# A change to a kernel

A Trainium2 kernel in raw Bass. Each change is traced through the code before it is run; then its result is given, and at the end why.

## The inputs

From the reference program:

~~~python
kernel_name = 'mk_gnn_resnorm_d2_gnn_r8_2e002e'
~~~

The reference program's inputs, by name, type and shape:

~~~text
x: float32 [12500, 64]
src: int32 [200000]
dst: int32 [200000]
edge_attr_64: float32 [200000, 64]
edge_weight1: float32 [200000, 1]
L0_gnn_W: float32 [64, 64]
L0_gnn_b: float32 [64]
L0_gnn_eps: float32 []
L1_gnn_W1: float32 [129, 64]
L1_gnn_b1: float32 [64]
L1_gnn_W2: float32 [64, 64]
L1_gnn_b2: float32 [64]
~~~

## The kernel

This version passes the check below.

~~~python
from contextlib import ExitStack
import concourse.bass as bass
from concourse import mybir
F32 = mybir.dt.float32
I32 = mybir.dt.int32
ALU = mybir.AluOpType
ACT = mybir.ActivationFunctionType
AX = mybir.AxisListType
P = 128
D = 64
N = 12500
E = 200000
TILES = 8
GROUP = P * TILES
RING = 7
TURNS = -(-E // (GROUP * RING))
GROUPS = TURNS * RING
E_PAD = GROUPS * GROUP
WIN = 96
BLK = 7
BATCH = P * BLK
BATCHES = -(-N // BATCH)
N_PAD = BATCHES * BATCH
COLS = N_PAD + WIN
HALF = GROUPS // 2
LN_EPS = 1e-5
ZERO_COLS = 790
STEPS = 5
assert HALF <= P and N < N_PAD and COLS % ZERO_COLS == 0 and TURNS < 2 ** STEPS and BATCHES <= WIN
def last_user(u, m):
    return (u - 2, m + 1) if u >= 2 else (RING - 1 - (RING - 1 - u) % 2, m)
def build(nc, x, src, dst, ea, ew, W, b, eps, W1, b1, W2, b2, out):
    ctx = ExitStack()
    with ctx:
        def sb(name, shape, dt=F32):
            return ctx.enter_context(nc.sbuf_tensor(name, shape, dt))
        def ps(name, cols):
            return ctx.enter_context(nc.psum_tensor(name, [P, cols], F32))
        def sem(name):
            return ctx.enter_context(nc.semaphore(name))
        def ring_sem(name):
            return [sem(f"{name}{u}") for u in range(RING)]
        A_dram = nc.dram_tensor("A_dram", (N_PAD, D), F32).ap()
        B_dram = nc.dram_tensor("B_dram", (COLS, D), F32).ap()
        x1_dram = nc.dram_tensor("x1_dram", (N_PAD, D), F32).ap()
        ident = sb("ident", [P, P])
        iota_i = sb("iota_i", [P, WIN], I32)
        window = sb("window", [P, WIN])
        ones = sb("ones", [P, P])
        zeros = sb("zeros", [P, ZERO_COLS])
        W_in = sb("W_in", [D, D])
        WT65 = sb("WT65", [D + 1, D])
        W1AB = sb("W1AB", [D + 1, 2 * D])
        W2_65 = sb("W2_65", [D + 1, D])
        w_edge = sb("w_edge", [P, D])
        eps_in = sb("eps_in", [D, 1])
        one_eps = sb("one_eps", [D, 1])
        ln_eps = sb("ln_eps", [P, 1])
        dst_i = sb("dst_i", [P, GROUPS, TILES], I32)
        dst_rel = sb("dst_rel", [P, GROUPS, TILES])
        low_g = sb("low_g", [HALF, 2])
        high_g = sb("high_g", [HALF, 2])
        diag = sb("diag", [HALF, 4, HALF])
        low_all = sb("low_all", [P, GROUPS])
        span = sb("span", [P, GROUPS])
        span_max = sb("span_max", [P, 1])
        low_i = sb("low_i", [P, GROUPS], I32)
        span_i = sb("span_i", [P, 1], I32)
        low_behind = sb("low_behind", [P, 2, TURNS + 2 ** (STEPS - 1)])
        batch_end = sb("batch_end", [P, BATCHES])
        is_final = sb("is_final", [P, TURNS, BATCHES])
        n_final = sb("n_final", [P, TURNS])
        final_i = sb("final_i", [P, TURNS + 1], I32)
        sum0 = sb("sum0", [D, COLS])
        sum1 = sb("sum1", [D + 1, COLS])
        idx = sb("idx", [P, RING, TILES], I32)
        attr = sb("attr", [P, RING, TILES * D])
        gat = sb("gat", [P, RING, TILES * D])
        msg = sb("msg", [P, RING, TILES, D + 1])
        hot = sb("hot", [P, RING, TILES, WIN])
        ew_t = sb("ew_t", [P, RING, TILES])
        B_win = sb("B_win", [WIN, RING, D])
        hotT = attr[0:WIN, 0:4, :].rearrange("p (w h) (j q) -> p w (h j) q", w=2, q=P)
        edge_term = attr[:, 4:6, :].rearrange("p w (j d) -> p w j d", d=D)
        dst_rows = hot.ap().rearrange("p u j q -> p (u j q)")[0:HALF, 0:2 * GROUP].rearrange(
            "p (h e) -> p h e", h=2).bitcast(I32)
        x_b = sb("x_b", [P, BLK, D])
        hT = sb("hT", [D + 1, BLK, P])
        y = sb("y", [P, BLK, D])
        stats = sb("stats", [P, BLK, 6])
        mean_var = sb("mean_var", [P, BLK, 2])
        std = sb("std", [P, BLK])
        rstd = sb("rstd", [P, BLK])
        x1_b = sb("x1_b", [P, BLK, D])
        x1T = sb("x1T", [D + 1, BLK, P])
        A_b = sb("A_b", [P, BLK, D])
        B_b = sb("B_b", [P, BLK, D])
        sum_ps = [ps(f"sum_ps{w}", 512) for w in range(2)]
        z_ps = [ps(f"z_ps{w}", 512) for w in range(2)]
        wide_ps = [ps(f"wide_ps{w}", 1024) for w in range(2)]
        waits_carried = sem("waits_carried")
        weights_in = sem("weights_in")
        rows_in = sem("rows_in")
        dst_in = sem("dst_in")
        ident_made = sem("ident_made")
        zeros_made = sem("zeros_made")
        dve_setup = sem("dve_setup")
        pe_setup = sem("pe_setup")
        sums_cleared = sem("sums_cleared")
        windows_known = sem("windows_known")
        window_moved = sem("window_moved")
        idx_in = ring_sem("idx_in")
        gathered = ring_sem("gathered")
        hot_made = ring_sem("hot_made")
        added = ring_sem("added")
        msg_made = ring_sem("msg_made")
        seg_done = ring_sem("seg_done")
        sum_kept = ring_sem("sum_kept")
        attr_in = ring_sem("attr_in")
        ew_in = ring_sem("ew_in")
        B_in = ring_sem("B_in")
        hot_turned = ring_sem("hot_turned")
        hotT_made = ring_sem("hotT_made")
        B_spread = ring_sem("B_spread")
        term_made = ring_sem("term_made")
        term_added = ring_sem("term_added")
        res_in = sem("res_in")
        hT_made = sem("hT_made")
        proj_done = sem("proj_done")
        y_made = sem("y_made")
        stats_made = sem("stats_made")
        var_made = sem("var_made")
        std_made = sem("std_made")
        rstd_made = sem("rstd_made")
        norm_made = sem("norm_made")
        norm_out = sem("norm_out")
        x_turned = sem("x_turned")
        x1_turned = sem("x1_turned")
        x1T_made = sem("x1T_made")
        AB_done = sem("AB_done")
        AB_copied = sem("AB_copied")
        A_out = sem("A_out")
        B_out = sem("B_out")
        dst_v = dst.rearrange("(g p j) -> p g j", p=P, j=TILES)
        def edges(t, u):
            return (t * RING + u) * GROUP
        def src_v(t, u):
            return src[bass.ds(edges(t, u), GROUP)].rearrange("(p j) -> p j", p=P)
        def ea_v(t, u):
            return ea[bass.ds(edges(t, u), GROUP), :].rearrange("(p j) d -> p (j d)", p=P)
        def ew_v(t, u):
            return ew[bass.ds(edges(t, u), GROUP), :].rearrange("(p j) o -> p (j o)", p=P)
        def batch_v(dram, s):
            return dram[bass.ds(s * BATCH, BATCH), :].rearrange("(p c) d -> p c d", p=P)
        def cols_v(sums, s):
            return sums[:, bass.ds(s * BATCH, BATCH)].rearrange("k (p c) -> k c p", p=P)
        def passes(eng):
            eng.wait_ge(windows_known, 1)
            return eng.snap(eng.value_load(span_i[0:1, 0:1], min_val=0, max_val=N_PAD - 1) // WIN + 1,
                            min_val=1, max_val=COLS // WIN)
        def window_start(eng, k, t, u):
            low = eng.value_load(low_i[0:1, bass.ds(t * RING + u, 1)], min_val=0, max_val=N_PAD - 1)
            start = start_regs[eng.engine]
            eng.reg_mov(start, low + k * WIN)
            eng.reg_alu(start, start, N_PAD, op=ALU.min)
            return eng.snap(start, min_val=0, max_val=N_PAD)
        start_regs = {eng.engine: eng.alloc_register("window_start") for eng in (nc.sync, nc.vector)}
        def carry_wait(eng):
            eng.sem_inc(waits_carried, 1)
        def first_credit(eng, *rings):
            for ring in rings:
                for u in range(RING):
                    eng.sem_inc(ring[u], 1)
        def turn_no(eng, k, t):
            return eng.snap(k * TURNS + t + 1)
        def each_turn(eng, layer, n_pass, body, batch, after_pass=None):
            with eng.Fori(0, n_pass) as k:
                with eng.Fori(0, TURNS) as t:
                    own = turn_no(eng, k, t)
                    m = turn_no(eng, k + n_pass, t) if layer else own
                    body(k, t, m, own)
                    last = k + 1 >= n_pass
                    before = eng.value_load(final_i[0:1, bass.ds(t, 1)], min_val=0, max_val=BATCHES)
                    after = eng.value_load(final_i[0:1, bass.ds(t + 1, 1)], min_val=0, max_val=BATCHES)
                    first = eng.snap(before * last, min_val=0, max_val=BATCHES)
                    end = eng.snap(after * last, min_val=0, max_val=BATCHES)
                    with eng.If(end > first):
                        with eng.Fori(first, end) as s:
                            batch(s, s + layer * BATCHES, m)
                        carry_wait(eng)
                if after_pass:
                    after_pass(k)
        block = ctx.enter_context(nc.Block())
        @block.sync
        def _(sp):
            def load_groups0(k):
                with sp.Fori(0, TURNS) as t:
                    m = turn_no(sp, k, t)
                    for u in range(RING):
                        sp.wait_ge(added[u], m)
                        sp.dma_start(idx[:, u, :], src_v(t, u)).then_inc(idx_in[u], 16)
                        sp.dma_start(attr[:, u, :], ea_v(t, u)).then_inc(attr_in[u], 16)
            load_groups0(0)
            n_pass = passes(sp)
            with sp.If(n_pass > 1):
                with sp.Fori(1, n_pass) as k:
                    load_groups0(k)
                carry_wait(sp)
            for u in range(RING):
                sp.wait_ge(added[u], n_pass * TURNS + 1)
            carry_wait(sp)
            with sp.Fori(0, n_pass) as k:
                with sp.Fori(0, TURNS) as t:
                    own = turn_no(sp, k, t)
                    for u in range(RING):
                        sp.wait_ge(term_added[u], own)
                        sp.dma_start(idx[:, u, :], src_v(t, u)).then_inc(idx_in[u], 16)
                        sp.wait_ge(term_made[u], own)
                        sp.dma_start(ew_t[:, u, :], ew_v(t, u)).then_inc(ew_in[u], 16)
                        start = window_start(sp, k, t, u)
                        sp.wait_ge(B_out, 16 * (BATCHES + 1))
                        sp.wait_ge(B_spread[u], own)
                        sp.dma_start(B_win[:, u, :], B_dram[bass.ds(start, WIN), :]).then_inc(B_in[u], 16)
        @block.gpsimd
        def _(pool):
            pool.memset(ident[:], 0.0).then_inc(ident_made, 1)
            pool.iota(iota_i[:], pattern=[[1, WIN]], base=0, channel_multiplier=0).then_inc(ident_made, 1)
            pool.wait_ge(ident_made, 2)
            pool.affine_select(out=ident[:], in_=ident[:], compare_op=ALU.not_equal, fill=1.0, base=0,
                               pattern=[[-1, P]], channel_multiplier=1).then_inc(ident_made, 1)
            def gather_pass(table, k):
                with pool.Fori(0, TURNS) as t:
                    m = turn_no(pool, k, t)
                    for u in range(RING):
                        pool.wait_ge(idx_in[u], m * 16)
                        pool.wait_ge(msg_made[u], m)
                        carry_wait(pool)
                        for j in range(TILES):
                            pool.indirect_dma_start(
                                out=gat[:, u, j * D:(j + 1) * D], out_offset=None, in_=table[:, :],
                                in_offset=bass.IndirectOffsetOnAxis(ap=idx[:, u, j:j + 1], axis=0),
                            ).then_inc(gathered[u], 16)
            gather_pass(x, 0)
            n_pass = passes(pool)
            with pool.If(n_pass > 1):
                with pool.Fori(1, n_pass) as k:
                    gather_pass(x, k)
                carry_wait(pool)
            pool.wait_ge(A_out, 16 * BATCHES)
            with pool.Fori(0, n_pass) as k:
                gather_pass(A_dram, k + n_pass)
        @block.scalar
        def _(act):
            first_credit(act, msg_made, hotT_made)
            act.dma_start(dst_rows, dst.rearrange("(h p e) -> p h e", h=2, p=HALF)).then_inc(rows_in, 16)
            act.wait_ge(zeros_made, 1)
            act.dma_start(sum0.ap().rearrange("p (r c) -> p r c", c=ZERO_COLS),
                          zeros[0:D, :].unsqueeze(1).to_broadcast([D, COLS // ZERO_COLS, ZERO_COLS])
                          ).then_inc(sums_cleared, 16)
            act.dma_start(dst_i[:], dst_v).then_inc(dst_in, 16)
            act.dma_start(eps_in[:], eps.to_broadcast([D, 1])).then_inc(weights_in, 16)
            act.dma_start(W_in[:], W).then_inc(weights_in, 16)
            act.dma_start(WT65[D:D + 1, :], b).then_inc(weights_in, 16)
            act.dma_start(W1AB[0:D, 0:D], W1[0:D, :]).then_inc(weights_in, 16)
            act.dma_start(W1AB[0:D, D:2 * D], W1[D:2 * D, :]).then_inc(weights_in, 16)
            act.dma_start(W1AB[D:D + 1, 0:D], b1).then_inc(weights_in, 16)
            act.dma_start(W1AB[D:D + 1, D:2 * D], zeros[0:1, 0:D]).then_inc(weights_in, 16)
            act.dma_start(W2_65[0:D, :], W2).then_inc(weights_in, 16)
            act.dma_start(W2_65[D:D + 1, :], b2).then_inc(weights_in, 16)
            act.dma_start(w_edge[:], W1[2 * D:2 * D + 1, :].to_broadcast([P, D])).then_inc(weights_in, 16)
            act.dma_start(B_dram[N_PAD:COLS, :], zeros[0:WIN, 0:D]).then_inc(B_out, 16)
            act.dma_start(sum1.ap().rearrange("p (r c) -> p r c", c=ZERO_COLS),
                          zeros[0:D + 1, :].unsqueeze(1).to_broadcast([D + 1, COLS // ZERO_COLS, ZERO_COLS])
                          ).then_inc(sums_cleared, 16)
            def relu(m, u):
                act.wait_ge(added[u], m + 1)
                act.wait_ge(seg_done[u], m)
                act.activation(msg[:, u, :, 0:D], gat[:, u, :].rearrange("p (j d) -> p j d", d=D),
                               ACT.Relu).then_inc(msg_made[u], 1)
            def root(c):
                act.wait_ge(var_made, c + 1)
                act.activation(std[:], mean_var[:, :, 1], ACT.Sqrt, bias=ln_eps[:, 0:1]).then_inc(std_made, 1)
            def turn0(k, t, m, own):
                for u in range(RING):
                    relu(m, u)
            def batch0(s, c, m):
                act.dma_start(x_b[:], batch_v(x, s)).then_inc(res_in, 16)
                root(c)
                act.wait_ge(norm_made, c + 1)
                act.dma_start(batch_v(x1_dram, s), x1_b[:]).then_inc(norm_out, 16)
                act.wait_ge(x1_turned, s + 1)
                act.activation(x1T[0:D], wide_ps[1][0:D, 0:BATCH].rearrange("k (c p) -> k c p", p=P),
                               ACT.Copy).then_inc(x1T_made, 1)
                act.wait_ge(AB_done, s + 1)
                AB = wide_ps[0][:, 0:BATCH].rearrange("p (c d) -> p c d", d=2 * D)
                act.activation(A_b[:], AB[:, :, 0:D], ACT.Copy).then_inc(AB_copied, 1)
                act.activation(B_b[:], AB[:, :, D:2 * D], ACT.Copy).then_inc(AB_copied, 1)
                act.wait_ge(AB_copied, s * 2 + 2)
                act.dma_start(batch_v(A_dram, s), A_b[:]).then_inc(A_out, 16)
                act.dma_start(batch_v(B_dram, s), B_b[:]).then_inc(B_out, 16)
                act.wait_ge(norm_out, c * 16 + 16)
                act.wait_ge(A_out, s * 16 + 16)
                act.wait_ge(B_out, s * 16 + 32)
            n_pass = passes(act)
            each_turn(act, 0, n_pass, turn0, batch0)
            def copy_turned(own, u):
                act.wait_ge(hot_turned[u], own + 1)
                v, c = last_user(u, own)
                act.wait_ge(B_spread[v], c)
                act.activation(hotT[:, u % 2], wide_ps[u % 2][0:WIN].rearrange("p (j q) -> p j q", q=P),
                               ACT.Copy).then_inc(hotT_made[u], 1)
            def turn1(k, t, m, own):
                copy_turned(own, 0)
                for u in range(RING):
                    if u + 1 < RING:
                        copy_turned(own, u + 1)
                    relu(m, u)
            def batch1(s, c, m):
                act.dma_start(x_b[:], batch_v(x1_dram, s)).then_inc(res_in, 16)
                act.wait_ge(sum_kept[RING - 1], m + 1)
                act.activation(hT[:], cols_v(sum1, s), ACT.Copy).then_inc(hT_made, 1)
                root(c)
                act.wait_ge(norm_made, c + 1)
                act.dma_start(batch_v(out, s), x1_b[:]).then_inc(norm_out, 16)
                act.wait_ge(norm_out, c * 16 + 16)
            each_turn(act, 1, n_pass, turn1, batch1)
            act.wait_ge(norm_out, 16 * 2 * BATCHES)
        @block.tensor
        def _(pe):
            first_credit(pe, seg_done, hot_turned, B_spread)
            pe.wait_ge(ident_made, 3)
            pe.wait_ge(dve_setup, 3)
            for h in range(2):
                pe.matmul(sum_ps[h][:, 0:HALF], ones[0:HALF, :], diag[:, h, :], start=True, stop=True)
                mm = pe.matmul(z_ps[h][:, 0:HALF], ones[0:HALF, :], diag[:, 2 + h, :], start=True, stop=True)
            mm.then_inc(pe_setup, 1)
            pe.wait_ge(weights_in, 16 * 10)
            pe.transpose(wide_ps[0][0:D, 0:D], W_in[:], ident[0:D, 0:D]).then_inc(pe_setup, 1)
            def segment_sums(m, u, rows):
                pe.wait_ge(msg_made[u], m + 1)
                pe.wait_ge(hot_made[u], m + 1)
                v, c = last_user(u, m)
                pe.wait_ge(sum_kept[v], c)
                for j in range(TILES):
                    mm = pe.matmul(sum_ps[u % 2][0:rows, 0:WIN], msg[:, u, j, 0:rows], hot[:, u, j, :],
                                   start=(j == 0), stop=(j == TILES - 1))
                mm.then_inc(seg_done[u], 1)
            def project(c, weights):
                pe.wait_ge(hT_made, c + 1)
                for r in range(BLK):
                    mm = pe.matmul(z_ps[0][:, r * D:(r + 1) * D], hT[:, r, :], weights[:], start=True, stop=True)
                mm.then_inc(proj_done, 1)
            def turn0(k, t, m, own):
                for u in range(RING):
                    segment_sums(m, u, D)
            def batch0(s, c, m):
                pe.wait_ge(res_in, s * 16 + 16)
                carry_wait(pe)
                for r in range(BLK):
                    mm = pe.transpose(wide_ps[0][0:D, r * P:(r + 1) * P], x_b[:, r, :], ident[:])
                mm.then_inc(x_turned, 1)
                project(c, WT65)
                pe.wait_ge(norm_made, c + 1)
                carry_wait(pe)
                for r in range(BLK):
                    mm = pe.transpose(wide_ps[1][0:D, r * P:(r + 1) * P], x1_b[:, r, :], ident[:])
                mm.then_inc(x1_turned, 1)
                pe.wait_ge(x1T_made, s + 1)
                for r in range(BLK):
                    mm = pe.matmul(wide_ps[0][:, r * P:(r + 1) * P], x1T[:, r, :], W1AB[:], start=True, stop=True)
                mm.then_inc(AB_done, 1)
            pe.wait_ge(windows_known, 1)
            n_pass = passes(pe)
            each_turn(pe, 0, n_pass, turn0, batch0)
            pe.wait_ge(AB_copied, 2 * BATCHES)
            def turn_hot(m, own, u):
                pe.wait_ge(hot_made[u], m + 1)
                v, c = last_user(u, own)
                pe.wait_ge(hotT_made[v], c)
                for j in range(TILES):
                    mm = pe.transpose(wide_ps[u % 2][0:WIN, j * P:(j + 1) * P], hot[:, u, j, :], ident[:])
                mm.then_inc(hot_turned[u], 1)
            def spread_B(m, own, u):
                pe.wait_ge(hotT_made[u], own + 1)
                pe.wait_ge(B_in[u], own * 16)
                v, c = last_user(u, m)
                pe.wait_ge(added[v], c)
                for j in range(TILES):
                    mm = pe.matmul(z_ps[u % 2][:, j * D:(j + 1) * D], hotT[:, u % 2, j, :], B_win[:, u, :],
                                   start=True, stop=True)
                mm.then_inc(B_spread[u], 1)
            def turn1(k, t, m, own):
                turn_hot(m, own, 0)
                for u in range(RING):
                    if u + 1 < RING:
                        turn_hot(m, own, u + 1)
                    spread_B(m, own, u)
                    if u >= 1:
                        segment_sums(m, u - 1, D + 1)
                segment_sums(m, RING - 1, D + 1)
            def batch1(s, c, m):
                project(c, W2_65)
                pe.wait_ge(y_made, c + 1)
                carry_wait(pe)
            each_turn(pe, 1, n_pass, turn1, batch1)
        @block.vector
        def _(dve):
            first_credit(dve, hot_made, added, sum_kept, term_made, term_added)
            dve.memset(zeros[:], 0.0).then_inc(zeros_made, 1)
            dve.memset(ln_eps[:], LN_EPS)
            dve.memset(ones[:], 1.0).then_inc(dve_setup, 1)
            dve.wait_ge(rows_in, 16)
            dve.tensor_reduce(low_g[:], dst_rows, AX.X, ALU.min)
            dve.tensor_reduce(high_g[:], dst_rows, AX.X, ALU.max).then_inc(dve_setup, 1)
            dve.wait_ge(ident_made, 3)
            dve.wait_ge(dve_setup, 2)
            for h in range(2):
                dve.tensor_scalar(diag[:, h, :], ident[0:HALF, 0:HALF], low_g[:, h:h + 1], None, ALU.mult)
                ins = dve.tensor_scalar(diag[:, 2 + h, :], ident[0:HALF, 0:HALF], high_g[:, h:h + 1], None,
                                        ALU.mult)
            ins.then_inc(dve_setup, 1)
            dve.tensor_copy(window[:], iota_i[:])
            dve.tensor_scalar(batch_end[:], iota_i[:, 0:BATCHES], 1.0, float(BATCH), ALU.add, ALU.mult)
            dve.memset(low_behind[:], float(N_PAD))
            dve.memset(final_i[:], 0)
            dve.memset(msg[:, :, :, D:D + 1], 1.0)
            dve.memset(hT[D:D + 1], 1.0)
            dve.memset(x1T[D:D + 1], 1.0)
            dve.wait_ge(pe_setup, 1)
            for h in range(2):
                ins = dve.tensor_copy(low_all[:, h * HALF:(h + 1) * HALF], sum_ps[h][:, 0:HALF])
            ins.then_inc(dve_setup, 1)
            dve.wait_ge(dve_setup, 4)
            for h in range(2):
                ins = dve.tensor_tensor(span[:, h * HALF:(h + 1) * HALF], z_ps[h][:, 0:HALF],
                                        low_all[:, h * HALF:(h + 1) * HALF], ALU.subtract)
            dve.tensor_copy(low_i[:], low_all[:])
            dve.tensor_reduce(low_behind[:, 0, 0:TURNS], low_all[:].rearrange("p (t u) -> p t u", u=RING),
                              AX.X, ALU.min).then_inc(dve_setup, 1)
            dve.wait_ge(dve_setup, 5)
            dve.tensor_reduce(span_max[:], span[:], AX.X, ALU.max)
            for n in range(STEPS):
                now, then = n % 2, 1 - n % 2
                dve.tensor_tensor(low_behind[:, then, 0:TURNS], low_behind[:, now, 0:TURNS],
                                  low_behind[:, now, 2 ** n:2 ** n + TURNS], ALU.min).then_inc(dve_setup, 1)
                dve.wait_ge(dve_setup, 6 + n)
            dve.tensor_tensor(is_final[:],
                              low_behind[:, STEPS % 2, 1:TURNS + 1].unsqueeze(2).to_broadcast([P, TURNS, BATCHES]),
                              batch_end[:].unsqueeze(1).to_broadcast([P, TURNS, BATCHES]), ALU.is_ge
                              ).then_inc(dve_setup, 1)
            dve.tensor_copy(span_i[:], span_max[:])
            dve.wait_ge(dve_setup, 6 + STEPS)
            dve.tensor_reduce(n_final[:], is_final[:], AX.X, ALU.add).then_inc(dve_setup, 1)
            dve.wait_ge(weights_in, 16 * 10)
            dve.tensor_scalar(one_eps[:], eps_in[:], 1.0, None, ALU.add)
            dve.wait_ge(pe_setup, 2)
            dve.tensor_copy(WT65[0:D, :], wide_ps[0][0:D, 0:D])
            dve.wait_ge(dst_in, 16)
            dve.tensor_tensor(dst_rel[:], dst_i[:], low_all[:].unsqueeze(2).to_broadcast([P, GROUPS, TILES]),
                              ALU.subtract)
            dve.wait_ge(dve_setup, 7 + STEPS)
            dve.tensor_copy(final_i[:, 1:TURNS + 1], n_final[:]).then_inc(windows_known, 1)
            def make_hot(t, m, u):
                dve.wait_ge(seg_done[u], m)
                dve.tensor_tensor(
                    hot[:, u],
                    dst_rel[:, bass.ds(t * RING + u, 1), :].rearrange("p g j -> p (g j)").unsqueeze(2)
                    .to_broadcast([P, TILES, WIN]),
                    window[:].unsqueeze(1).to_broadcast([P, TILES, WIN]), ALU.is_equal,
                ).then_inc(hot_made[u], 1)
            def keep_sums(k, t, m, u, rows, sums):
                start = window_start(dve, k, t, u)
                dve.wait_ge(seg_done[u], m + 1)
                if u == 0:
                    dve.wait_ge(sum_kept[RING - 1], m)
                else:
                    dve.wait_ge(sum_kept[u - 1], m + 1)
                cols = sums[0:rows, bass.ds(start, WIN)]
                dve.tensor_tensor(cols, sum_ps[u % 2][0:rows, 0:WIN], cols, ALU.add).then_inc(sum_kept[u], 1)
            def residual_and_norm(layer, c):
                dve.wait_ge(proj_done, c + 1)
                dve.wait_ge(res_in, c * 16 + 16)
                proj = z_ps[0][:, 0:BLK * D].rearrange("p (c d) -> p c d", d=D)
                if layer == 0:
                    dve.scalar_tensor_tensor(out=y[:], in0=proj, scalar=0.0, in1=x_b[:],
                                             op0=ALU.max, op1=ALU.add).then_inc(y_made, 1)
                else:
                    dve.tensor_tensor(y[:], proj, x_b[:], ALU.add).then_inc(y_made, 1)
                dve.wait_ge(y_made, c + 1)
                for r in range(BLK):
                    ins = dve.bn_stats(stats[:, r, :], y[:, r, :])
                ins.then_inc(stats_made, 1)
                dve.wait_ge(stats_made, c + 1)
                carry_wait(dve)
                for r in range(BLK):
                    ins = dve.bn_aggr(mean_var[:, r, :], stats[:, r, :])
                ins.then_inc(var_made, 1)
                dve.wait_ge(std_made, c + 1)
                dve.reciprocal(rstd[:], std[:]).then_inc(rstd_made, 1)
                dve.wait_ge(rstd_made, c + 1)
                for r in range(BLK):
                    ins = dve.tensor_scalar(x1_b[:, r, :], y[:, r, :], mean_var[:, r, 0:1],
                                            rstd[:, r:r + 1], ALU.subtract, ALU.mult)
                ins.then_inc(norm_made, 1)
            def turn0(k, t, m, own):
                make_hot(t, m, 0)
                for u in range(RING):
                    dve.wait_ge(gathered[u], m * (16 * TILES))
                    dve.wait_ge(attr_in[u], m * 16)
                    dve.tensor_tensor(gat[:, u, :], gat[:, u, :], attr[:, u, :], ALU.add).then_inc(added[u], 1)
                    if u + 1 < RING:
                        make_hot(t, m, u + 1)
                    if u >= 1:
                        keep_sums(k, t, m, u - 1, D, sum0)
                keep_sums(k, t, m, RING - 1, D, sum0)
            def batch0(s, c, m):
                dve.wait_ge(x_turned, s + 1)
                dve.wait_ge(sum_kept[RING - 1], m + 1)
                dve.scalar_tensor_tensor(out=hT[0:D], in0=wide_ps[0][0:D, 0:BATCH].rearrange("k (c p) -> k c p", p=P),
                                         scalar=one_eps[:, 0:1], in1=cols_v(sum0, s),
                                         op0=ALU.mult, op1=ALU.add).then_inc(hT_made, 1)
                residual_and_norm(0, c)
            def move_window(before, k):
                dve.tensor_scalar(window[:], window[:], float(WIN), None, ALU.add).then_inc(window_moved, 1)
                dve.wait_ge(window_moved, before + k + 1)
                carry_wait(dve)
            n_pass = passes(dve)
            dve.wait_ge(sums_cleared, 32)
            each_turn(dve, 0, n_pass, turn0, batch0, lambda k: move_window(0, k))
            dve.tensor_copy(window[:], iota_i[:]).then_inc(window_moved, 1)
            dve.wait_ge(window_moved, n_pass + 1)
            carry_wait(dve)
            def edge_terms(own, u):
                dve.wait_ge(ew_in[u], own * 16)
                v, c = last_user(u, own)
                dve.wait_ge(term_added[v], c)
                dve.tensor_tensor(edge_term[:, u % 2], ew_t[:, u, :].unsqueeze(2).to_broadcast([P, TILES, D]),
                                  w_edge[:].unsqueeze(1).to_broadcast([P, TILES, D]), ALU.mult
                                  ).then_inc(term_made[u], 1)
            def add_terms(m, own, u):
                rows = gat[:, u, :].rearrange("p (j d) -> p j d", d=D)
                dve.wait_ge(gathered[u], m * (16 * TILES))
                dve.wait_ge(term_made[u], own + 1)
                dve.tensor_tensor(rows, rows, edge_term[:, u % 2], ALU.add).then_inc(term_added[u], 1)
                dve.wait_ge(term_added[u], own + 1)
                dve.wait_ge(B_spread[u], own + 1)
                dve.tensor_tensor(gat[:, u, :], z_ps[u % 2][:], gat[:, u, :], ALU.add).then_inc(added[u], 1)
            def turn1(k, t, m, own):
                make_hot(t, m, 0)
                edge_terms(own, 0)
                for u in range(RING):
                    if u + 1 < RING:
                        make_hot(t, m, u + 1)
                        edge_terms(own, u + 1)
                    add_terms(m, own, u)
                    if u >= 1:
                        keep_sums(k, t, m, u - 1, D + 1, sum1)
                keep_sums(k, t, m, RING - 1, D + 1, sum1)
            def batch1(s, c, m):
                residual_and_norm(1, c)
            each_turn(dve, 1, n_pass, turn1, batch1, lambda k: move_window(n_pass + 1, k))
def kernel(x, src, dst, edge_attr_64, edge_weight1, L0_gnn_W, L0_gnn_b, L0_gnn_eps, L1_gnn_W1, L1_gnn_b1,
           L1_gnn_W2, L1_gnn_b2):
    import numpy as np
    import concourse.bacc as bacc
    from concourse.bass_utils import run_bass_kernel_spmd
    def padded(a, rows, value=0):
        a = np.ascontiguousarray(a)
        return np.concatenate([a, np.full((rows - a.shape[0],) + a.shape[1:], value, a.dtype)])
    def row(a):
        return np.ascontiguousarray(a).reshape(1, -1)
    arrays = {
        "x": padded(x, N_PAD),
        "src": padded(src, E_PAD),
        "dst": padded(dst, E_PAD, N),
        "ea": padded(edge_attr_64, E_PAD),
        "ew": padded(edge_weight1, E_PAD),
        "W": np.ascontiguousarray(L0_gnn_W),
        "b": row(L0_gnn_b),
        "eps": row(L0_gnn_eps),
        "W1": np.ascontiguousarray(L1_gnn_W1),
        "b1": row(L1_gnn_b1),
        "W2": np.ascontiguousarray(L1_gnn_W2),
        "b2": row(L1_gnn_b2),
    }
    arrays = {f"in_{name}": a for name, a in arrays.items()}
    nc = bacc.Bacc("TRN2", target_bir_lowering=False, num_devices=1)
    args = [nc.dram_tensor(name, a.shape, mybir.dt.from_np(a.dtype), kind="ExternalInput").ap()
            for name, a in arrays.items()]
    out = nc.dram_tensor("out_nodes", (N_PAD, D), F32, kind="ExternalOutput").ap()
    build(nc, *args, out)
    results = run_bass_kernel_spmd(nc, [arrays], core_ids=[0]).results
    return results[0]["out_nodes"][:N]
~~~

## The check

Each version is built for the chip and then run in the instruction-level simulator with its race detector on. The run must end, and the outputs must be finite and agree with the reference within bounds. A version can fail by a data race, a semaphore race, a deadlock, NaN or inf, wrong values, a read of memory that it has not written, or a refusal by the build. The simulator fills memory that was never written with NaN and refuses most reads of bytes that still belong to an earlier tile. The race detector takes semaphore waits and drains, with what follows from them, as order. Queue order serves between TensorE's matmuls and transposes, except in the row-tile case below; on another engine it does not order a compute instruction's write after an earlier compute instruction's read, whatever the distance. It also counts as data races, when nothing orders them, two engines on one PSUM bank and 32-partition quadrant, reads included; two matmuls from different row tiles of one tiling mode into one bank and quadrant; and two Pool instructions in which different Q7 cores both read or both write the same 16 partitions, the cores being counted from each operand's start partition. A wait on an engine's compute instruction covers its earlier compute instructions. Most reads of SBUF or PSUM bytes last written under another tensor's name are refused, padding included.

## Change 1, to the kernel above

~~~diff
--- before.py
+++ after.py
@@ -16,6 +16,8 @@
 TURNS = -(-E // (GROUP * RING))
 GROUPS = TURNS * RING
 E_PAD = GROUPS * GROUP
+LAST_EDGES = E - (GROUPS - 1) * GROUP
+LAST_TILES = -(-LAST_EDGES // P)
 WIN = 96
 BLK = 7
 BATCH = P * BLK
@@ -133,14 +135,13 @@
         std_made = sem("std_made")
         rstd_made = sem("rstd_made")
         norm_made = sem("norm_made")
-        norm_out = sem("norm_out")
+        stored = sem("stored")
         x_turned = sem("x_turned")
         x1_turned = sem("x1_turned")
         x1T_made = sem("x1T_made")
         AB_done = sem("AB_done")
-        AB_copied = sem("AB_copied")
-        A_out = sem("A_out")
-        B_out = sem("B_out")
+        A_copied = sem("A_copied")
+        B_copied = sem("B_copied")
         dst_v = dst.rearrange("(g p j) -> p g j", p=P, j=TILES)
         def edges(t, u):
             return (t * RING + u) * GROUP
@@ -164,6 +165,7 @@
             eng.reg_mov(start, low + k * WIN)
             eng.reg_alu(start, start, N_PAD, op=ALU.min)
             return eng.snap(start, min_val=0, max_val=N_PAD)
+        ALL_STORED = 16 * (1 + 3 * BATCHES)
         start_regs = {eng.engine: eng.alloc_register("window_start") for eng in (nc.sync, nc.vector)}
         def carry_wait(eng):
             eng.sem_inc(waits_carried, 1)
@@ -218,7 +220,7 @@
                         sp.wait_ge(term_made[u], own)
                         sp.dma_start(ew_t[:, u, :], ew_v(t, u)).then_inc(ew_in[u], 16)
                         start = window_start(sp, k, t, u)
-                        sp.wait_ge(B_out, 16 * (BATCHES + 1))
+                        sp.wait_ge(stored, ALL_STORED)
                         sp.wait_ge(B_spread[u], own)
                         sp.dma_start(B_win[:, u, :], B_dram[bass.ds(start, WIN), :]).then_inc(B_in[u], 16)
         @block.gpsimd
@@ -228,25 +230,30 @@
             pool.wait_ge(ident_made, 2)
             pool.affine_select(out=ident[:], in_=ident[:], compare_op=ALU.not_equal, fill=1.0, base=0,
                                pattern=[[-1, P]], channel_multiplier=1).then_inc(ident_made, 1)
+            def gather_group(table, m, u, tiles):
+                pool.wait_ge(idx_in[u], m * 16)
+                pool.wait_ge(msg_made[u], m)
+                carry_wait(pool)
+                for j in range(tiles):
+                    pool.indirect_dma_start(
+                        out=gat[:, u, j * D:(j + 1) * D], out_offset=None, in_=table[:, :],
+                        in_offset=bass.IndirectOffsetOnAxis(ap=idx[:, u, j:j + 1], axis=0),
+                    ).then_inc(gathered[u], 16 if j + 1 < tiles else 16 * (TILES + 1 - tiles))
             def gather_pass(table, k):
-                with pool.Fori(0, TURNS) as t:
-                    m = turn_no(pool, k, t)
+                with pool.Fori(0, TURNS - 1) as t:
                     for u in range(RING):
-                        pool.wait_ge(idx_in[u], m * 16)
-                        pool.wait_ge(msg_made[u], m)
-                        carry_wait(pool)
-                        for j in range(TILES):
-                            pool.indirect_dma_start(
-                                out=gat[:, u, j * D:(j + 1) * D], out_offset=None, in_=table[:, :],
-                                in_offset=bass.IndirectOffsetOnAxis(ap=idx[:, u, j:j + 1], axis=0),
-                            ).then_inc(gathered[u], 16)
+                        gather_group(table, turn_no(pool, k, t), u, TILES)
+                m = turn_no(pool, k, TURNS - 1)
+                for u in range(RING - 1):
+                    gather_group(table, m, u, TILES)
+                gather_group(table, m, RING - 1, LAST_TILES)
             gather_pass(x, 0)
             n_pass = passes(pool)
             with pool.If(n_pass > 1):
                 with pool.Fori(1, n_pass) as k:
                     gather_pass(x, k)
                 carry_wait(pool)
-            pool.wait_ge(A_out, 16 * BATCHES)
+            pool.wait_ge(stored, ALL_STORED)
             with pool.Fori(0, n_pass) as k:
                 gather_pass(A_dram, k + n_pass)
         @block.scalar
@@ -268,7 +275,7 @@
             act.dma_start(W2_65[0:D, :], W2).then_inc(weights_in, 16)
             act.dma_start(W2_65[D:D + 1, :], b2).then_inc(weights_in, 16)
             act.dma_start(w_edge[:], W1[2 * D:2 * D + 1, :].to_broadcast([P, D])).then_inc(weights_in, 16)
-            act.dma_start(B_dram[N_PAD:COLS, :], zeros[0:WIN, 0:D]).then_inc(B_out, 16)
+            act.dma_start(B_dram[N_PAD:COLS, :], zeros[0:WIN, 0:D]).then_inc(stored, 16)
             act.dma_start(sum1.ap().rearrange("p (r c) -> p r c", c=ZERO_COLS),
                           zeros[0:D + 1, :].unsqueeze(1).to_broadcast([D + 1, COLS // ZERO_COLS, ZERO_COLS])
                           ).then_inc(sums_cleared, 16)
@@ -287,20 +294,17 @@
                 act.dma_start(x_b[:], batch_v(x, s)).then_inc(res_in, 16)
                 root(c)
                 act.wait_ge(norm_made, c + 1)
-                act.dma_start(batch_v(x1_dram, s), x1_b[:]).then_inc(norm_out, 16)
+                act.dma_start(batch_v(x1_dram, s), x1_b[:]).then_inc(stored, 16)
                 act.wait_ge(x1_turned, s + 1)
                 act.activation(x1T[0:D], wide_ps[1][0:D, 0:BATCH].rearrange("k (c p) -> k c p", p=P),
                                ACT.Copy).then_inc(x1T_made, 1)
                 act.wait_ge(AB_done, s + 1)
-                AB = wide_ps[0][:, 0:BATCH].rearrange("p (c d) -> p c d", d=2 * D)
-                act.activation(A_b[:], AB[:, :, 0:D], ACT.Copy).then_inc(AB_copied, 1)
-                act.activation(B_b[:], AB[:, :, D:2 * D], ACT.Copy).then_inc(AB_copied, 1)
-                act.wait_ge(AB_copied, s * 2 + 2)
-                act.dma_start(batch_v(A_dram, s), A_b[:]).then_inc(A_out, 16)
-                act.dma_start(batch_v(B_dram, s), B_b[:]).then_inc(B_out, 16)
-                act.wait_ge(norm_out, c * 16 + 16)
-                act.wait_ge(A_out, s * 16 + 16)
-                act.wait_ge(B_out, s * 16 + 32)
+                act.activation(A_b[:], wide_ps[0][:, 0:BATCH].rearrange("p (r d) -> p r d", d=2 * D)[:, :, 0:D],
+                               ACT.Copy).then_inc(A_copied, 1)
+                act.wait_ge(A_copied, s + 1)
+                act.dma_start(batch_v(A_dram, s), A_b[:]).then_inc(stored, 16)
+                act.wait_ge(B_copied, s + 1)
+                act.dma_start(batch_v(B_dram, s), B_b[:]).then_inc(stored, 16)
             n_pass = passes(act)
             each_turn(act, 0, n_pass, turn0, batch0)
             def copy_turned(own, u):
@@ -317,14 +321,11 @@
                     relu(m, u)
             def batch1(s, c, m):
                 act.dma_start(x_b[:], batch_v(x1_dram, s)).then_inc(res_in, 16)
-                act.wait_ge(sum_kept[RING - 1], m + 1)
-                act.activation(hT[:], cols_v(sum1, s), ACT.Copy).then_inc(hT_made, 1)
                 root(c)
                 act.wait_ge(norm_made, c + 1)
-                act.dma_start(batch_v(out, s), x1_b[:]).then_inc(norm_out, 16)
-                act.wait_ge(norm_out, c * 16 + 16)
+                act.dma_start(batch_v(out, s), x1_b[:]).then_inc(stored, 16)
             each_turn(act, 1, n_pass, turn1, batch1)
-            act.wait_ge(norm_out, 16 * 2 * BATCHES)
+            act.wait_ge(stored, ALL_STORED + 16 * BATCHES)
         @block.tensor
         def _(pe):
             first_credit(pe, seg_done, hot_turned, B_spread)
@@ -369,10 +370,12 @@
                 for r in range(BLK):
                     mm = pe.matmul(wide_ps[0][:, r * P:(r + 1) * P], x1T[:, r, :], W1AB[:], start=True, stop=True)
                 mm.then_inc(AB_done, 1)
+                pe.wait_ge(A_copied, s + 1)
+                pe.wait_ge(B_copied, s + 1)
+                carry_wait(pe)
             pe.wait_ge(windows_known, 1)
             n_pass = passes(pe)
             each_turn(pe, 0, n_pass, turn0, batch0)
-            pe.wait_ge(AB_copied, 2 * BATCHES)
             def turn_hot(m, own, u):
                 pe.wait_ge(hot_made[u], m + 1)
                 v, c = last_user(u, own)
@@ -477,7 +480,7 @@
                     dve.wait_ge(sum_kept[u - 1], m + 1)
                 cols = sums[0:rows, bass.ds(start, WIN)]
                 dve.tensor_tensor(cols, sum_ps[u % 2][0:rows, 0:WIN], cols, ALU.add).then_inc(sum_kept[u], 1)
-            def residual_and_norm(layer, c):
+            def residual_and_norm(layer, c, stored_before):
                 dve.wait_ge(proj_done, c + 1)
                 dve.wait_ge(res_in, c * 16 + 16)
                 proj = z_ps[0][:, 0:BLK * D].rearrange("p (c d) -> p c d", d=D)
@@ -498,6 +501,7 @@
                 dve.wait_ge(std_made, c + 1)
                 dve.reciprocal(rstd[:], std[:]).then_inc(rstd_made, 1)
                 dve.wait_ge(rstd_made, c + 1)
+                dve.wait_ge(stored, stored_before)
                 for r in range(BLK):
                     ins = dve.tensor_scalar(x1_b[:, r, :], y[:, r, :], mean_var[:, r, 0:1],
                                             rstd[:, r:r + 1], ALU.subtract, ALU.mult)
@@ -519,7 +523,10 @@
                 dve.scalar_tensor_tensor(out=hT[0:D], in0=wide_ps[0][0:D, 0:BATCH].rearrange("k (c p) -> k c p", p=P),
                                          scalar=one_eps[:, 0:1], in1=cols_v(sum0, s),
                                          op0=ALU.mult, op1=ALU.add).then_inc(hT_made, 1)
-                residual_and_norm(0, c)
+                residual_and_norm(0, c, s * 48 + 16)
+                dve.wait_ge(AB_done, s + 1)
+                dve.tensor_copy(B_b[:], wide_ps[0][:, 0:BATCH].rearrange("p (r d) -> p r d", d=2 * D)[:, :, D:2 * D]
+                                ).then_inc(B_copied, 1)
             def move_window(before, k):
                 dve.tensor_scalar(window[:], window[:], float(WIN), None, ALU.add).then_inc(window_moved, 1)
                 dve.wait_ge(window_moved, before + k + 1)
@@ -557,7 +564,10 @@
                         keep_sums(k, t, m, u - 1, D + 1, sum1)
                 keep_sums(k, t, m, RING - 1, D + 1, sum1)
             def batch1(s, c, m):
-                residual_and_norm(1, c)
+                dve.wait_ge(sum_kept[RING - 1], m + 1)
+                dve.wait_ge(proj_done, c)
+                dve.tensor_copy(hT[:], cols_v(sum1, s)).then_inc(hT_made, 1)
+                residual_and_norm(1, c, s * 16 + ALL_STORED)
             each_turn(dve, 1, n_pass, turn1, batch1, lambda k: move_window(n_pass + 1, k))
 def kernel(x, src, dst, edge_attr_64, edge_weight1, L0_gnn_W, L0_gnn_b, L0_gnn_eps, L1_gnn_W1, L1_gnn_b1,
            L1_gnn_W2, L1_gnn_b2):
@@ -567,14 +577,19 @@
     def padded(a, rows, value=0):
         a = np.ascontiguousarray(a)
         return np.concatenate([a, np.full((rows - a.shape[0],) + a.shape[1:], value, a.dtype)])
+    def edges_padded(a, value=0):
+        a = padded(a, E_PAD, value)
+        last = a[-GROUP:].reshape(TILES, P, *a.shape[1:])
+        a[-GROUP:] = last.swapaxes(0, 1).reshape(GROUP, *a.shape[1:])
+        return a
     def row(a):
         return np.ascontiguousarray(a).reshape(1, -1)
     arrays = {
         "x": padded(x, N_PAD),
-        "src": padded(src, E_PAD),
-        "dst": padded(dst, E_PAD, N),
-        "ea": padded(edge_attr_64, E_PAD),
-        "ew": padded(edge_weight1, E_PAD),
+        "src": edges_padded(src),
+        "dst": edges_padded(dst, N),
+        "ea": edges_padded(edge_attr_64),
+        "ew": edges_padded(edge_weight1),
         "W": np.ascontiguousarray(L0_gnn_W),
         "b": row(L0_gnn_b),
         "eps": row(L0_gnn_eps),
~~~

### Trace

1. Hunks in order.
- `LAST_EDGES`, `LAST_TILES`: new constants.
- Semaphores: `norm_out`, `A_out`, `B_out` merge into `stored`; `AB_copied` splits into `A_copied`, `B_copied`.
- `ALL_STORED` = 16 × (1 + 3 × BATCHES).
- Sync: the `B_win` load waits `stored >= ALL_STORED`.
- Pool: last turn peeled, last group gathers `LAST_TILES` tiles into `gat`; the layer-1 gather waits on `stored`.
- Act: the `B_dram` tail and all stores count on `stored`; the `B_b` copy leaves `batch0`; the trailing store waits go; the `hT` copy leaves `batch1`.
- PE: `batch0` ends with waits on `A_copied` and `B_copied`; the `AB_copied` wait goes.
- DVE: a `stored` wait before `x1_b` is written; the `B_b` copy from `wide_ps[0]`; the `hT` copy from `sum1`.
- Host: `edges_padded` permutes the last group.

2. Numbers. GROUP = 1024, TURNS = ceil(200000/7168) = 28, GROUPS = 196, E_PAD = 200704. LAST_EDGES = 200000 − 199680 = 320, LAST_TILES = 3. BATCH = 896, BATCHES = 14, N_PAD = 12544, ALL_STORED = 16 × 43 = 688.

3. Host permutation. `last.swapaxes(0, 1)` puts old edge j × 128 + p at position p × 8 + j, which `src_v` reads as partition p, tile j. The 320 real edges fall in tiles 0, 1 and half of tile 2. Tiles 3 to 7 hold padding with dst = N = 12500. The right side is a reshape of a swapped view, hence a copy, so the assignment does not overlap itself. All four edge arrays get the same permutation, and the group's minimum and maximum dst are unchanged.

4. Short gather. For tiles = 8 the last increment is 16 × (9 − 8) = 16, total 128. For tiles = 3 it is 16 + 16 + 16 × 6 = 128, so `dve.wait_ge(gathered[6], m * 128)` is met. Can it be met early? The Trainium skill, DMA: Bandwidth & Descriptors, states that the excess of a larger multiple of 16 is added by Pool, and that only the full count means landed. The wait asks for the full total, so all three gathers are in. Is `gat[:, 6, 192:512]` written? Yes, by turn 27's gather and add under the name `gat`: stale but finite. Those messages go to node 12500, a padding row dropped by `[:N]`, and no real edge reads it as a source. This hunk holds.

5. `stored` in layer 0. The zero tail gives 16; each batch adds 48.
- s = 0: DVE waits 16 before writing `x1_b`. The three stores of batch 0 follow `norm_made`, so only the tail can supply it.
- s = 1: waits 64, everything issued so far.
- s = 7: 352 = 16 + 7 × 48. s = 13: 640; the end value is 688.
Every wait equals the sum of all increments that can have been issued, since batch s's first store needs `norm_made >= s + 1`, which follows the wait. No ambiguity arises there. Sync and Pool wait 688; layer-1 stores depend on `B_win` and the gathers, which follow those waits, so 688 has one source too.

6. Overwrites of `A_b` and `B_b`. Act writes `A_b` of batch s after `act.wait_ge(norm_made, c + 1)`, which follows DVE's `stored` wait covering batch s − 1's stores. DVE writes `B_b` after the same wait in its own stream. Both are ordered.

7. `x_b` reload. `act.dma_start(x_b[:], batch_v(x, s + 1))` follows `norm_made` (DVE's read of `x_b` is earlier and was waited on through `y_made`) and `AB_done` (PE's transposes are earlier). In layer 1, `x1_dram` batch s is read without Act's own store wait; Act has passed `relu`, waiting on `added`, which follows `B_spread`, `B_in` and Sync's wait for 688. The chain closes it.

8. The split copy out of `wide_ps[0]`. The tensor is [128, 1024] fp32, two banks of 512 columns. PE writes block r at columns r × 128 to r × 128 + 127: r = 0..3 in the first bank, r = 4..6 in the second. Act reads `[:, :, 0:D]`: columns 0–63, 128–191, … 768–831. DVE reads `[:, :, D:2 * D]`: 64–127, 192–255, … 832–895. Both touch both banks on all 128 partitions, so all four quadrants.

9. What orders those two reads? Act: `act.wait_ge(AB_done, s + 1)`, then the activation, `then_inc(A_copied, 1)`. DVE: `dve.wait_ge(AB_done, s + 1)`, then `tensor_copy(B_b...)`, `then_inc(B_copied, 1)`. DVE has no wait on `A_copied`. Its `stored` wait at s = 0 is 16, from the zero tail, long before Act's copy; its last wait on Act is `std_made`, also earlier. Act waits on `B_copied` only after its own copy and the `A_dram` store, which orders the store of `B_b` and not the earlier PSUM read. PE's two waits come after both. So one increment of `AB_done` releases both engines onto the same banks. The Trainium skill, PSUM — Partial Sum Buffer, states that a ScalarE read with a VectorE read on one bank and quadrant collides even at disjoint columns, raising an error and returning wrong data. The check counts this as a data race, reads included. It occurs at the first batch of layer 0, s = 0, and again in every one up to s = 13.

10. PE's new waits. `A_copied` and `B_copied` each reach s + 1 per batch, so the next transposes into `wide_ps[0]`, and layer 1's `turn_hot`, follow both reads. No cycle: both copies need only `AB_done`. `wide_ps[1]` was read by Act before `x1T_made`, which PE waited on.

11. Layer 1 `hT` on DVE. SBUF to SBUF fp32, 65 partitions, legal. `sum_kept[6] >= m + 1` covers the read of `sum1`; `proj_done >= c` (14 at s = 0, 27 at s = 13) covers PE's previous read of `hT`. `x1_b` waits 688 + 16s: 688, then 704, last 896; Act ends on 688 + 224 = 912. The counts agree. The next turn's `keep_sums` may update `sum1` after this read on the same engine, but it waits on `seg_done` of the next turn, which PE issues after `project`, itself after `hT_made`.

12. Build. Semaphores drop by one. Pool calls `turn_no` more often, once a pass for the peeled turn, with `TURNS - 1` as a plain integer, and inside the `u` loop for the other turns; whether the register allocator copes is not shown by the printed lines.

13. Weighing. Counts, the short gather and the SBUF reuse all close. The fault that remains is step 9: Act and DVE read the same two banks of `wide_ps[0]` with no order between them, on every schedule, at the first layer-0 batch. Nothing traced fails earlier. The forecast is a data race of the PSUM bank kind.

Verdict before the run: it fails with a data race (chance of passing: 3 in 100).

### Result

The version failed with a data race.

~~~text
PsumBankConflict: PSUM bank conflict (core 0): Activation READ(wide_ps0) and the earlier DVE READ(wide_ps0) both use PSUM bank 4, partitions 0-31, and nothing orders them: the earlier instruction is DVE instruction #102 and engine Activation is only synchronized with DVE instructions through #101.
Prior Instruction I-3122 : DVE TensorCopy wait:S[AB_done]>=R[DVE_tmp_3071] out=[dt.float32@B_b_set:[[448, 128], [1, 448]]] in=[dt.float32@wide_ps0_set+64:[[1024, 128], [128, 7], [1, 64]]]  update:S[B_copied]++1
Current Instruction I-1900 : ACT Activation wait:S[AB_done]>=R[Activation_tmp_1891] out=[dt.float32@A_b_set:[[448, 128], [1, 448]]] in=[dt.float32@wide_ps0_set:[[1024, 128], [128, 7], [1, 64]], 0, 1, 0] func=ActivationFunctionType.Copy  update:S[A_copied]++1
~~~

## Trying a fix

Step 9 found this fault. The message's prior instruction is DVE #102, the `B_b` TensorCopy; its current one is Activation's `A_b` copy, synchronized with DVE only through #101. Both read bank 4 of `wide_ps0`, partitions 0-31. One read must wait for the other.

~~~diff
--- before.py
+++ after.py
@@ -525,5 +525,5 @@
                                          op0=ALU.mult, op1=ALU.add).then_inc(hT_made, 1)
                 residual_and_norm(0, c, s * 48 + 16)
-                dve.wait_ge(AB_done, s + 1)
+                dve.wait_ge(A_copied, s + 1)
                 dve.tensor_copy(B_b[:], wide_ps[0][:, 0:BATCH].rearrange("p (r d) -> p r d", d=2 * D)[:, :, D:2 * D]
                                 ).then_inc(B_copied, 1)
~~~

`A_copied >= s + 1` puts the DVE read after Act's read, and Act's own wait on `AB_done` carries PE's writes along. Act's copy does not need `B_copied` of that batch, so no cycle forms, and the next `A_copied` increment needs a later `norm_made`. The number of DVE waits stays the same. The `stored` counts, the `hT` reuse and the short gather recount cleanly; a second fault hidden behind the first is the remaining risk. Chance of passing: 90 in 100.

The patched version passed the check.

The run confirms that the reads of `wide_ps[0]` are now ordered and that no second fault stops the check; the patched version was not run on a chip. The patch cures the fault and keeps each copy on its engine, but gives up any overlap of the `A_b` and `B_b` copies. "One read must wait for the other" is too strong: giving each engine its own bank would also do. No hunk was tested alone.

## Why change 1 failed

The deciding rule is the check's: two engines on one PSUM bank and quadrant race, reads included. The Trainium skill, PSUM — Partial Sum Buffer, agrees. In the kernel before change 1 both copies ran on Act, so no second engine read those banks at that point.

A chip would be harmed when the reads overlap: that page reports a collision error and wrong data for a ScalarE read against a VectorE read at disjoint columns. This kernel on a chip: not run.

The trace in hindsight. Steps 8 and 9 decided it, and they hold: the column ranges agree with the access patterns in the message, and the pair released by `AB_done` is the pair reported. The recount confirms 320, 3, 688, 352, 640, 896 and 912. The message does not name the batch, so step 9's s = 0 is likely rather than shown. Step 12 left the builder's handling of the extra `turn_no` calls open; the version built and ran, which settles it. The patched version keeps the short gather, the `stored` counts and the DVE `hT` copy, and passes with them, which agrees with steps 3 to 5 and 11 in the simulator. The trace named no second fault, and the passing run shows none.

To carry over. When a copy out of PSUM is split between ScalarE and VectorE, map each access pattern to banks and quadrants: interleaved columns can share banks even when no byte is shared. Reads that share a bank and quadrant then need an order between them, by a direct wait as here or through a chain of waits, or a split that gives each engine its own banks or quadrants, for which the 512-column fp32 bank boundary is one place. The same holds for any two engines that access PSUM, and for writes as well as reads.
